# A change to a kernel

A Trainium2 kernel in Tile for eight cores. Each change is traced through the code before it is run; then its result is given, and at the end why.

## The inputs

From the reference program:

~~~python
kernel_name = 'mk_prb_d1_jaxref_r8_792660'
~~~

The reference program's inputs, by name, type and shape, before any split over the cores:

~~~text
L0_attn_resid: bfloat16 [4, 1024, 256]
L0_attn_norm_w: bfloat16 [256]
L0_attn_skip_w: bfloat16 [512, 256]
L0_attn_in_w: bfloat16 [512, 256]
L0_attn_conv_w: bfloat16 [512, 4]
L0_attn_conv_b: bfloat16 [512]
L0_attn_wd1: bfloat16 [128, 512]
L0_attn_wd2: bfloat16 [512, 128]
L0_attn_wd2_b: bfloat16 [512]
L0_attn_wB: bfloat16 [16, 512]
L0_attn_wC: bfloat16 [16, 512]
L0_attn_A_log: bfloat16 [512, 16]
L0_attn_W_D: bfloat16 [512]
L0_attn_out_w: bfloat16 [256, 512]
L0_ffn_Wr: bfloat16 [256, 8]
L0_ffn_W1: bfloat16 [8, 256, 512]
L0_ffn_V1: bfloat16 [8, 256, 512]
L0_ffn_W2: bfloat16 [8, 512, 256]
~~~

## The kernel

This version passes the check below.

~~~python
import concourse.bass as bass
import concourse.tile as tile
from concourse import mybir
from concourse.libnrt import PhysicalAddress, get_dma_mask_from_physical, logical_to_physical_core_id
F32 = mybir.dt.float32
BF16 = mybir.dt.bfloat16
U32 = mybir.dt.uint32
I32 = mybir.dt.int32
ACT = mybir.ActivationFunctionType
ALU = mybir.AluOpType
AX = mybir.AxisListType
ET = mybir.EngineType
L = 1024
D = 256
E = 512
EH = 256
N = 16
NE = 8
FF = 512
EPS = 1e-5
CHUNKS = [(0, 256), (256, 512), (768, 256)]
NCH = len(CHUNKS)
NG = 4
NB = 15
def input_shard_spec():
    return {
        "L0_attn_resid": (("core_a", "core_b"), None, None),
        "L0_attn_skip_w": ("hbm", None),
        "L0_attn_wd2": ("hbm", None),
        "L0_attn_wd2_b": ("hbm",),
        "L0_attn_A_log": ("hbm", None),
        "L0_attn_W_D": ("hbm",),
    }
def kernel(tc, ins, outs):
    from contextlib import ExitStack
    with ExitStack() as st:
        _body(tc, ins, outs, st)
def _body(tc, ins, outs, st):
    nc = tc.nc
    out = outs[0]
    x_in = ins["L0_attn_resid"]
    pid = nc.partition_id()
    j = pid % 2
    def pool(name, bufs=1):
        return st.enter_context(tc.sbuf_pool(name=name, bufs=bufs))
    def psum(name, bufs):
        return st.enter_context(tc.psum_pool(name=name, bufs=bufs))
    cp = pool("const")
    sm = pool("small", 1)
    dap = pool("dap", 10)
    hp = pool("hp", 4)
    hpp = pool("hpp", 5)
    mp = pool("moe", 3)
    slp = pool("slp", 6)
    xsp = pool("xsp", 2)
    wep = pool("wep", 4)
    cbp = pool("cbp", 5)
    dgp = pool("dgp", 10)
    dr = st.enter_context(tc.tile_pool(name="dram", bufs=1, space=bass.MemoryType.DRAM))
    ps_mm = psum("psmm", 3)
    ps_b = psum("psb", 3)
    ps_y = psum("psy", 1)
    yrecv = [cp.tile([128, 2, n // 2], BF16, name=f"yrecv{c}") for c, (t0, n) in enumerate(CHUNKS)]
    gath = [dr.tile([8, n // 2, D], BF16, name=f"gath{c}") for c, (t0, n) in enumerate(CHUNKS)]
    ident = cp.tile([128, 128], BF16, name="ident")
    zero = cp.tile([128, 512], BF16, name="zero")
    nc.vector.memset(zero[:], 0.0)
    nc.gpsimd.memset(ident[:], 1.0)
    nc.gpsimd.affine_select(out=ident[:], in_=ident[:], compare_op=ALU.is_equal, fill=0.0,
                            base=0, pattern=[[-1, 128]], channel_multiplier=1)
    cc = st.enter_context(tc.collective(
        replica_groups=[list(range(8))],
        shared_outs=[t[:] for t in yrecv] + [t[:] for t in gath],
        sems=2 * NCH))
    st.enter_context(tc.manual_schedule(engines={ET.PE, ET.Activation, ET.DVE, ET.Pool}))
    def ctile(shape, dt, name):
        return cp.tile(shape, dt, name=name)
    dma = nc.sync.dma_start
    adma = nc.scalar.dma_start
    xa = ctile([128, 8, D], BF16, "xa")
    xv = x_in[0].rearrange("(i p) d -> p i d", p=128)
    inw = ctile([128, 4, D], BF16, "inw")
    nw = ctile([128, 2], BF16, "nw")
    cw = ctile([128, 4, 4], BF16, "cw")
    alog = ctile([128, 2, N], BF16, "alog")
    cb = ctile([128, 4], BF16, "cb")
    wd1 = ctile([128, E], BF16, "wd1")
    wbc = ctile([32, E], BF16, "wbc")
    wd2 = ctile([128, 2, 128], BF16, "wd2")
    wd2b = ctile([128, 2], BF16, "wd2b")
    skw = ctile([128, 2, D], BF16, "skw")
    wD = ctile([128, 2], BF16, "wD")
    xo = ctile([128, 4, D], BF16, "xo")
    wr = ctile([128, 2, NE], BF16, "wr")
    outw = ctile([128, 2, E], BF16, "outw")
    dma(out=xa[:, 0:2, :], in_=xv[:, 0:2, :])
    adma(out=inw[:], in_=ins["L0_attn_in_w"].rearrange("(i p) d -> p i d", p=128))
    dma(out=cw[:], in_=ins["L0_attn_conv_w"].rearrange("(i p) k -> p i k", p=128))
    adma(out=alog[:], in_=ins["L0_attn_A_log"].rearrange("(i p) n -> p i n", p=128))
    dma(out=nw[:], in_=ins["L0_attn_norm_w"].rearrange("(k p) -> p k", p=128))
    dma(out=wd1[:], in_=ins["L0_attn_wd1"][:, :])
    dma(out=wbc[0:16, :], in_=ins["L0_attn_wB"][:, :])
    dma(out=wbc[16:32, :], in_=ins["L0_attn_wC"][:, :])
    dma(out=wd2[:], in_=ins["L0_attn_wd2"].rearrange("(i p) r -> p i r", p=128))
    dma(out=cb[:], in_=ins["L0_attn_conv_b"].rearrange("(i p) -> p i", p=128))
    dma(out=xa[:, 2:8, :], in_=xv[:, 2:8, :])
    dma(out=wd2b[:], in_=ins["L0_attn_wd2_b"].rearrange("(i p) -> p i", p=128))
    for c, (t0, n) in enumerate(CHUNKS):
        k = n // 256
        i0 = t0 // 256
        dma(out=xo[:, i0:i0 + k, :],
            in_=x_in[0, bass.ds(j * (n // 2) + t0, n // 2), :].rearrange("(i p) d -> p i d", p=128))
    dma(out=skw[:], in_=ins["L0_attn_skip_w"].rearrange("(i p) d -> p i d", p=128))
    dma(out=wD[:], in_=ins["L0_attn_W_D"].rearrange("(i p) -> p i", p=128))
    dma(out=wr[:], in_=ins["L0_ffn_Wr"].rearrange("(k p) e -> p k e", p=128))
    dma(out=outw[:], in_=ins["L0_attn_out_w"].rearrange("(i p) e -> p i e", p=128))
    dcw = ctile([128, 4, 4, 128], BF16, "dcw")
    def prep_dcw():
        for i in range(4):
            nc.gpsimd.affine_select(out=dcw[:, i, :, :], in_=cw[:, i, :].unsqueeze(2).to_broadcast([128, 4, 128]),
                                    compare_op=ALU.is_equal, fill=0.0, base=0, pattern=[[0, 4], [-1, 128]], channel_multiplier=1)
    irep = ctile([128, 128, NG], BF16, "irep")
    def prep_irep():
        nc.gpsimd.memset(irep[:], 1.0)
        nc.gpsimd.affine_select(out=irep[:], in_=irep[:], compare_op=ALU.is_equal, fill=0.0,
                                base=0, pattern=[[-1, 128], [0, NG]], channel_multiplier=1)
    ones = ctile([128, 128], BF16, "ones")
    nc.vector.memset(ones[:], 1.0)
    iota8 = ctile([128, 4, 8], F32, "iota8")
    thr = ctile([128, NE, 4], F32, "thr")
    iob = ctile([1, NB, NE], F32, "iob")
    tri = ctile([128, 128], BF16, "tri")
    def prep_router():
        for e in range(8):
            nc.gpsimd.memset(iota8[:, :, e:e + 1], float(e))
        for k in range(4):
            nc.gpsimd.memset(thr[:, :, k:k + 1], 128.0 * k + 0.5)
        for k in range(NB):
            nc.gpsimd.memset(iob[:, k:k + 1, :], k + 0.5)
        nc.gpsimd.memset(tri[:], 1.0)
        nc.gpsimd.affine_select(out=tri[:], in_=tri[:], compare_op=ALU.is_gt, fill=0.0,
                                base=0, pattern=[[1, 128]], channel_multiplier=-1)
    xs_d = dr.tile([NB * 128, D], BF16, name="xs_d")
    y_d = dr.tile([NB * 128, D], BF16, name="y_d")
    fill = []
    ZW = 1032
    zd = dr.tile([8, 128 * ZW], BF16, name="zd")
    def fill_zd(q):
        dma(out=zd[2 * q:2 * q + 2, :].rearrange("a f -> (a f)").rearrange("(p f) -> p f", p=128).rearrange("p (k f) -> p k f", f=344),
            in_=zero[:, 0:344].unsqueeze(1).to_broadcast([128, 6, 344]))
    def fill_xs():
        fill.append(dma(out=xs_d[:].rearrange("(b p) d -> p b d", p=128),
                        in_=zero[:, 0:D].unsqueeze(1).to_broadcast([128, NB, D])))
    xin = ctile([128, 4, 3 + L], BF16, "xin")
    nc.gpsimd.memset(xin[:, :, 0:3], 0.0)
    rot = {"k": 0, "seq": [(ps_mm, "mm")] * 3 + [(ps_y, "py1")]}
    def banks(*seq):
        rot["seq"] = list(seq)
    def bank():
        rot["k"] += 1
        return rot["seq"][rot["k"] % len(rot["seq"])]
    def mm512():
        p, tag = bank()
        return p.tile([128, 512], F32, name="mm", tag=tag)
    def mmb():
        p, tag = bank()
        return p.tile([128, 1024], BF16, name="mmb", tag=tag)
    pw = ps_y.tile([128, 512], F32, name="pw", tag="py0")
    def warm(k):
        for _ in range(k):
            nc.tensor.matmul(pw[:], lhsT=zero[:, 0:128], rhs=zero[:], start=True, stop=True)
    warm(9)
    negA = ctile([128, 2, N], F32, "negA")
    def prep_negA():
        nc.scalar.activation(negA[:], alog[:], ACT.Exp)
        nc.vector.tensor_scalar(negA[:], negA[:], -1.0, None, op0=ALU.mult)
    mva = ctile([128, 8, 2], F32, "mva")
    s12 = ctile([128, 8], F32, "s12")
    rnT = ctile([128, 2, L], BF16, "rnT")
    rn = xa
    def stats(mv, xt, i):
        stt = sm.tile([128, nc.vector.BN_STATS_DIM], F32, name=f"bnst{i % 2}")
        nc.vector.bn_stats(stt[:], xt[:, i, :])
        nc.vector.bn_aggr(mv[:, i, :], stt[:])
    def front_stats(b0, b1):
        for i in range(b0, b1):
            stats(mva, xa, i)
    mhalf = ctile([128, 8], F32, "mhalf")
    nc.gpsimd.memset(mhalf[:], -0.5)
    def rsqrt(dst, var, scale, eps):
        nc.vector.tensor_scalar(dst, var, scale, eps, op0=ALU.mult, op1=ALU.add)
        nc.gpsimd.tensor_tensor(dst, dst, mhalf[:, 0:dst.shape[1]], op=ALU.pow)
    def front_sd(b0, b1):
        rsqrt(s12[:, b0:b1], mva[:, b0:b1, 1], 1.0 + EPS, EPS * EPS)
    def front_rn(b0, b1):
        for i in range(b0, b1):
            nc.vector.tensor_scalar(rn[:, i, :], xa[:, i, :], mva[:, i, 0:1], s12[:, i:i + 1],
                                    op0=ALU.subtract, op1=ALU.mult)
    def front_ln_b(b0, b1):
        pt = mmb()
        w = (b1 - b0) * 128
        for kk in range(2):
            for i in range(b0, b1):
                o = kk * w + (i - b0) * 128
                nc.tensor.transpose(pt[:, o:o + 128], rn[:, i, kk * 128:(kk + 1) * 128], ident[:])
        src = pt[:, 0:2 * w].rearrange("p (k t) -> p k t", k=2)
        if b0 in (0, 2):
            nc.vector.tensor_copy(rnT[:, :, b0 * 128:b1 * 128], src)
        else:
            nc.scalar.copy(rnT[:, :, b0 * 128:b1 * 128], src)
    nwf = ctile([128, 2], F32, "nwf")
    cbf = ctile([128, 4], F32, "cbf")
    wd2bf = ctile([128, 2], F32, "wd2bf")
    inwT = ctile([128, 2, E], BF16, "inwT")
    skwT = ctile([128, 2, EH], BF16, "skwT")
    wd1T = ctile([128, 4, 128], BF16, "wd1T")
    wbcT = ctile([128, 4, 32], BF16, "wbcT")
    wd2T = ctile([128, EH], BF16, "wd2T")
    dwD = ctile([128, 2, 128], BF16, "dwD")
    def prep_inw():
        for kk in range(2):
            pt = mmb()
            for i in range(4):
                nc.tensor.transpose(pt[:, i * 128:(i + 1) * 128], inw[:, i, kk * 128:(kk + 1) * 128], ident[:])
            if kk == 0:
                nc.scalar.activation(inwT[:, kk, :], pt[:, 0:512], ACT.Copy, scale=nwf[:, kk:kk + 1])
            else:
                nc.vector.tensor_scalar(inwT[:, kk, :], pt[:, 0:512], nwf[:, kk:kk + 1], None, op0=ALU.mult)
    def prep_wd():
        pt = mmb()
        for i in range(4):
            nc.tensor.transpose(pt[:, i * 128:(i + 1) * 128], wd1[:, i * 128:(i + 1) * 128], ident[:])
            nc.tensor.transpose(pt[:, 512 + i * 32:512 + (i + 1) * 32], wbc[:, i * 128:(i + 1) * 128], ident[0:32, 0:32])
        nc.vector.tensor_copy(wd1T[:].rearrange("p i r -> p (i r)"), pt[:, 0:512])
        nc.vector.tensor_copy(wbcT[:].rearrange("p i r -> p (i r)"), pt[:, 512:640])
        pt = mmb()
        for i in range(2):
            nc.tensor.transpose(pt[:, i * 128:(i + 1) * 128], wd2[:, i, :], ident[:])
        nc.vector.tensor_copy(wd2T[:], pt[:, 0:256])
        nc.vector.tensor_copy(cbf[:], cb[:])
        nc.vector.tensor_copy(wd2bf[:], wd2b[:])
        nc.gpsimd.affine_select(out=dwD[:], in_=wD[:].unsqueeze(2).to_broadcast([128, 2, 128]),
                                compare_op=ALU.is_equal, fill=0.0, base=0, pattern=[[0, 2], [-1, 128]], channel_multiplier=1)
    def prep_skip():
        pt = mmb()
        for kk in range(2):
            for i in range(2):
                nc.tensor.transpose(pt[:, (2 * kk + i) * 128:(2 * kk + i + 1) * 128],
                                    skw[:, i, kk * 128:(kk + 1) * 128], ident[:])
        for kk in range(2):
            nc.scalar.activation(skwT[:, kk, :], pt[:, kk * 256:256 + kk * 256], ACT.Copy, scale=nwf[:, kk:kk + 1])
    carry = ctile([128, N, 2], F32, "carry")
    cdram = dr.tile([N, L], BF16, name="cdram")
    ctt = ctile([16, 512], BF16, "ctt")
    class Front:
        pass
    ft = {}
    def ftile(c, shape, dt, name):
        key = (name, c % 2)
        if key not in ft:
            ft[key] = pool(f"ft_{name}{c % 2}")
        return ft[key].tile(shape, dt, name=f"{name}{c % 2}")
    def front_steps(c):
        t0, n = CHUNKS[c]
        nb = n // 128
        fr = Front()
        fr.c = c
        steps = []
        evac = nc.vector.tensor_copy if c == 0 else nc.scalar.copy
        meng = nc.gpsimd if c == 2 else nc.vector
        def alloc():
            fr.xc = ftile(c, [128, 4, n], BF16, "xc")
            fr.g = ftile(c, [128, 2, n], BF16, "g")
            fr.r = ftile(c, [128, n], BF16, "r")
            fr.dl = ftile(c, [128, 2, n], F32, "dl")
            fr.ct = ctt[:, 0:n]
            fr.cbc = []
            fr.dg = []
            fr.bn = ftile(c, [128, nb, N], BF16, "bn")
            fr.u = ftile(c, [128, 2, n], BF16, "u")
            fr.uT = ftile(c, [128, nb, EH], BF16, "uT")
        def inproj(i):
            if i == 0:
                alloc()
            p = mm512()
            for kk in range(2):
                nc.tensor.matmul(p[:, 0:n], lhsT=inwT[:, kk, i * 128:(i + 1) * 128], rhs=rnT[:, kk, t0:t0 + n],
                                 start=kk == 0, stop=kk == 1)
            if c == 0 and i % 2 == 0:
                nc.vector.tensor_copy(xin[:, i, 3 + t0:3 + t0 + n], p[:, 0:n])
            else:
                nc.scalar.copy(xin[:, i, 3 + t0:3 + t0 + n], p[:, 0:n])
        def conv(i):
            p = mm512()
            for k in range(4):
                nc.tensor.matmul(p[:, 0:n], lhsT=dcw[:, i, k, :], rhs=xin[:, i, t0 + k:t0 + k + n],
                                 start=k == 0, stop=k == 3)
            nc.scalar.activation(fr.xc[:, i, :], p[:, 0:n], ACT.Silu, bias=cbf[:, i:i + 1])
        def skip(i):
            p = mm512()
            for kk in range(2):
                nc.tensor.matmul(p[:, 0:n], lhsT=skwT[:, kk, i * 128:(i + 1) * 128], rhs=rnT[:, kk, t0:t0 + n],
                                 start=kk == 0, stop=kk == 1)
            nc.scalar.activation(fr.g[:, i, :], p[:, 0:n], ACT.Silu)
        def rproj():
            p = mm512()
            for i in range(4):
                nc.tensor.matmul(p[:, 0:n], lhsT=wd1T[:, i, :], rhs=fr.xc[:, i, :], start=i == 0, stop=i == 3)
            evac(fr.r[:], p[:, 0:n])
        def cproj():
            p = mm512()
            for i in range(4):
                nc.tensor.matmul(p[0:16, 0:n], lhsT=wbcT[:, i, 16:32], rhs=fr.xc[:, i, :], start=i == 0, stop=i == 3)
            evac(fr.ct, p[0:16, 0:n])
            dma(out=cdram[:, t0:t0 + n], in_=fr.ct)
            for k in range(N // NG):
                t = cbp.tile([128, NG, n], BF16, name="cbc")
                dma(out=t[:], in_=cdram[k * NG:(k + 1) * NG, t0:t0 + n].unsqueeze(0).to_broadcast([128, NG, n]))
                fr.cbc.append(t)
        def bproj():
            fr.pbn = p = mm512()
            for b in range(nb):
                for i in range(4):
                    nc.tensor.matmul(p[:, b * 16:(b + 1) * 16], lhsT=fr.xc[:, i, b * 128:(b + 1) * 128],
                                     rhs=wbcT[:, i, 0:16], start=i == 0, stop=i == 3)
        def bevac():
            nc.vector.tensor_copy(fr.bn[:].rearrange("p b n -> p (b n)"), fr.pbn[:, 0:nb * 16])
        def delta(i):
            p = mm512()
            nc.tensor.matmul(p[:, 0:n], lhsT=wd2T[:, i * 128:(i + 1) * 128], rhs=fr.r[:], start=True, stop=True)
            nc.scalar.activation(fr.dl[:, i, :], p[:, 0:n], ACT.Softplus, bias=wd2bf[:, i:i + 1])
        def umul():
            for i in range(2):
                meng.tensor_mul(fr.u[:, i, :], fr.dl[:, i, :], fr.xc[:, bass.ds(j * 2 + i, 1), :].rearrange("p a t -> p (a t)"))
        def mkdg(k):
            if c > 0:
                if k == 0:
                    dma(out=zd[0:2 * nb, :].rearrange("q (t w) -> t q w", w=ZW)[:, :, 0:8],
                        in_=fr.bn[:].rearrange("p b (h n) -> p (b h) n", h=2))
                if k < 2:
                    ts = []
                    for b in range(nb):
                        t = dgp.tile([128, 128, 8], BF16, name="dg")
                        dma(out=t[:], in_=zd[2 * b + k, 0:128 * 1024].rearrange("(p t n) -> p t n", p=128, n=8))
                        ts.append(t)
                    fr.dg.append(ts)
                return
            t = dgp.tile([128, nb, 128, NG], BF16, name="dg")
            shp = [128, nb, 128, NG]
            nc.vector.tensor_tensor(t[:], irep[:].unsqueeze(1).to_broadcast(shp),
                                    fr.bn[:, :, k * NG:(k + 1) * NG].unsqueeze(2).to_broadcast(shp), op=ALU.mult)
            fr.dg.append(t)
        def utr():
            pt = mmb()
            for b in range(nb):
                for i in range(2):
                    nc.tensor.transpose(pt[:, b * 256 + i * 128:b * 256 + (i + 1) * 128],
                                        fr.u[:, i, b * 128:(b + 1) * 128], ident[:])
            if c == 0:
                nc.vector.tensor_copy(fr.uT[:].rearrange("p b e -> p (b e)"), pt[:, 0:nb * 256])
            else:
                nc.scalar.copy(fr.uT[:].rearrange("p b e -> p (b e)"), pt[:, 0:nb * 256])
        pre = [lambda i=i: inproj(i) for i in range(4)]
        silu = [lambda i=i: conv(i) for i in range(4)] + [lambda: skip(0), lambda: skip(1)]
        post = [rproj, lambda: delta(0), lambda: delta(1), cproj, (bproj, bevac), lambda: mkdg(0), umul, utr]
        if c == 0:
            post = [rproj, (bproj, bevac), lambda: mkdg(0), lambda: delta(0), lambda: delta(1), umul, utr, cproj]
        fr.mkdg = mkdg
        return fr, pre, silu, post
    y2s = [ctile([128, 2, 2, n // 2], BF16, f"y2_{c}") for c, (t0, n) in enumerate(CHUNKS)]
    class Scan:
        def __init__(self, fr, dve_q=()):
            self.fr = fr
            self.dve_q = dve_q
            self.das = {}
            self.next_exp = 0
            self.qs = {}
            self.pbs = {}
            self.acc_done = 0
            self.py = []
        def exps(self, upto, most=99, least=-1):
            n = CHUNKS[self.fr.c][1]
            while self.next_exp <= min(2 * upto + 1, 2 * N - 1) and (most > 0 or self.next_exp <= least):
                p, i = self.next_exp // 2, self.next_exp % 2
                if n == 512 or i == 0:
                    self.dat = dap.tile([128, 512], F32, name="da")
                da = self.dat[:] if n == 512 else self.dat[:, i * n:(i + 1) * n]
                nc.scalar.activation(da, self.fr.dl[:, i, :], ACT.Exp, scale=negA[:, i, p:p + 1])
                self.das[p, i] = da
                self.next_exp += 1
                most -= 1
        def dbx(self, k):
            if k in self.pbs or k >= 2 * N:
                return
            fr = self.fr
            n = CHUNKS[fr.c][1]
            p = k // 2
            pb = ps_b.tile([128, 512], F32, name="pb")
            for o, kk in ((0, k),) if n == 512 else ((0, 2 * p), (n, 2 * p + 1)):
                i = kk % 2
                for b in range(n // 128):
                    nc.tensor.matmul(pb[:, o + b * 128:o + (b + 1) * 128], lhsT=fr.uT[:, b, i * 128:(i + 1) * 128],
                                     rhs=fr.dg[p // NG][:, b, :, p % NG] if fr.c == 0 else fr.dg[p // 8][b][:, :, p % 8],
                                     start=True, stop=True)
                self.pbs[kk] = pb[:, o:o + n]
        def scan(self, k):
            fr = self.fr
            c = fr.c
            n = CHUNKS[c][1]
            p, i = k // 2, k % 2
            if i == 0:
                self.h = hpp.tile([128, 2, n], BF16, name="h")
            da = self.das.pop((p, i))
            nc.vector.tensor_tensor_scan(self.h[:, i, :], da, self.pbs[k],
                                         0.0 if c == 0 else carry[:, p, i:i + 1], ALU.mult, ALU.add)
            if i == 1:
                if p % NG == 1 and p // NG + 1 < N // NG:
                    fr.mkdg(p // NG + 1)
                h = self.h
                q = hp.tile([128, 2, n], BF16, name="q")
                eng = nc.vector if p in self.dve_q else nc.gpsimd
                eng.tensor_tensor(q[:], h[:], fr.cbc[p // NG][:, p % NG:p % NG + 1, :].to_broadcast([128, 2, n]), op=ALU.mult)
                if c < NCH - 1:
                    nc.gpsimd.tensor_copy(carry[:, p, :], h[:, :, n - 1])
                self.qs[p] = q
        def accum(self, upto):
            fr = self.fr
            n = CHUNKS[fr.c][1]
            xo_ = [fr.xc[:, bass.ds(j * 2 + i, 1), :].rearrange("p a t -> p (a t)") for i in range(2)]
            while self.acc_done <= min(upto, N - 1):
                p = self.acc_done
                last = p == N - 1
                if p == 0:
                    if n == 512:
                        ys = [ps_y.tile([128, 512], F32, name="py", tag=f"py{i}") for i in range(2)]
                        self.py = [y[:] for y in ys]
                        for i in range(2):
                            nc.tensor.matmul(self.py[i], lhsT=dwD[:, i, :], rhs=xo_[i], start=True, stop=False)
                    else:
                        y = ps_y.tile([128, 512], F32, name="py", tag="py0")
                        self.py = [y[:, 0:n], y[:, n:2 * n], y[:]]
                        nc.tensor.matmul(y[:], lhsT=zero[:, 0:128], rhs=zero[:], start=True, stop=False)
                        for i in range(2):
                            nc.tensor.matmul(self.py[i], lhsT=dwD[:, i, :], rhs=xo_[i], start=False, stop=False)
                q = self.qs.pop(p)
                if n == 512:
                    for i in range(2):
                        nc.tensor.matmul(self.py[i], lhsT=ident[:], rhs=q[:, i, :], start=False, stop=last)
                else:
                    nc.tensor.matmul(self.py[2], lhsT=ident[:], rhs=q[:].rearrange("p i t -> p (i t)"), start=False, stop=last)
                if last:
                    for i in range(2):
                        nc.vector.tensor_tensor(y2s[fr.c][:, :, i, :], self.py[i].rearrange("p (h t) -> p h t", h=2),
                                                fr.g[:, i, :].rearrange("p (h t) -> p h t", h=2), op=ALU.mult)
                self.acc_done += 1
    res = ctile([128, 4, D], F32, "res")
    wts = ctile([128, 2, 4], F32, "wts")
    posu = ctile([128, 4, 2], I32, "posu")
    blk = ctile([1, NB], I32, "blk")
    xn = ctile([128, 4, D], BF16, "xn")
    mvo = ctile([128, 4, 2], F32, "mvo")
    s1o = ctile([128, 4], F32, "s1o")
    onesf = ctile([128, NE], F32, "onesf")
    nc.gpsimd.memset(onesf[:], 1.0)
    def moe_ln():
        for o, k, n in ((0, 1, 1), (2, 2, 2), (6, 1, 1)):
            d = {0: 0, 2: 1, 6: 3}[o]
            nc.vector.tensor_copy(mvo[:, d:d + n, :], mva[:, bass.ds(j * k + o, n), :])
        rsqrt(s1o[:], mvo[:, :, 1], 1.0, EPS)
    xrT = inw[:].rearrange("p (k i) d -> p k (i d)", k=2)
    lg = ctile([128, 4, NE], F32, "lg")
    ex = ctile([128, 4, NE], F32, "ex")
    scattered = []
    def after(a, b):
        tc.add_manual_dep(a.ins, b.ins.name, mybir.DependencyInfo(mybir.DependencyClass.Sync, mybir.DependencyReason.DATA),
                          reason="rows written at run-time places")
    def moe_units():
        mv, s1 = mvo, s1o
        bc = [128, 4, NE]
        t_ = {k: sm.tile([128, 4, NE], F32, name=k) for k in ("lgt", "ng", "m8", "idf", "ka", "kb", "ta", "tb", "pos")}
        idx = sm.tile([128, 4, 8], U32, name="idx")
        s_ = {k: sm.tile([128, 4], F32, name=k) for k in ("a1", "b1", "mx", "sums")}
        hot = sm.tile([128, 4, NE], BF16, name="hot")
        pr = sm.tile([128, 5, NE], F32, name="pr")
        gt = sm.tile([128, NE, 4], F32, name="gt")
        nbl = sm.tile([128, NE], F32, name="nbl")
        bend = sm.tile([128, NE], F32, name="bend")
        bst = sm.tile([128, NE], F32, name="bst")
        posf = sm.tile([128, 4, 2], F32, name="posf")
        ge = sm.tile([1, NB, NE], F32, name="ge")
        blf = sm.tile([1, NB], F32, name="blf")
        pc = sm.tile([128, 5, NE], F32, name="pc")
        pp = {}
        v = nc.vector
        def tr(dst, src, eng):
            pt = mmb()
            for kk in range(2):
                for i in range(4):
                    nc.tensor.transpose(pt[:, kk * 512 + i * 128:kk * 512 + (i + 1) * 128],
                                        src[:, i, kk * 128:(kk + 1) * 128], ident[:])
            eng(dst, pt[:].rearrange("p (k t) -> p k t", k=2))
        def u_xn():
            for i in range(4):
                v.tensor_scalar(xn[:, i, :], xo[:, i, :], mv[:, i, 0:1], s1[:, i:i + 1],
                                        op0=ALU.subtract, op1=ALU.mult)
        def u_res():
            v.tensor_scalar(s_["a1"][:], s1[:], 1.0, None, op0=ALU.add)
            v.tensor_mul(s_["b1"][:], mv[:, :, 0], s1[:])
            v.tensor_scalar(s_["b1"][:], s_["b1"][:], -1.0, None, op0=ALU.mult)
        def u_res2(i):
            nc.gpsimd.tensor_scalar(res[:, i, :], xo[:, i, :], s_["a1"][:, i:i + 1], s_["b1"][:, i:i + 1],
                                    op0=ALU.mult, op1=ALU.add)
        def u_logits():
            p = mm512()
            for kk in range(2):
                nc.tensor.matmul(p[:, 32:40], lhsT=ones[:], rhs=wr[:, kk, :], start=kk == 0, stop=kk == 1)
            for i in range(4):
                for kk in range(2):
                    nc.tensor.matmul(p[:, i * 8:(i + 1) * 8], lhsT=xrT[:, kk, i * 128:(i + 1) * 128], rhs=wr[:, kk, :],
                                     start=kk == 0, stop=kk == 1)
            pp["l"] = p
        def u_logits2():
            v.tensor_copy(pc[:].rearrange("p a e -> p (a e)"), pp["l"][:, 0:40])
        def maxes():
            for i in range(4):
                v.max(t_["m8"][:, i, :], t_["ng"][:, i, :])
        def idxs():
            for i in range(4):
                v.max_index(idx[:, i, :], t_["m8"][:, i, :], t_["ng"][:, i, :])
        def onehots():
            v.tensor_tensor(t_["ka"][:], iota8[:], t_["idf"][:, :, 0:1].to_broadcast(bc), op=ALU.is_equal)
            v.tensor_tensor(t_["kb"][:], iota8[:], t_["idf"][:, :, 1:2].to_broadcast(bc), op=ALU.is_equal)
        def ranks():
            p = mm512()
            for i in range(5):
                k = min(i, 3) + (i < 4)
                for a in range(k if i < 4 else 4):
                    nc.tensor.matmul(p[:, i * 8:(i + 1) * 8], lhsT=tri[:] if a == i else ones[:], rhs=hot[:, a, :],
                                     start=a == 0, stop=a == (k if i < 4 else 4) - 1)
            pp["r"] = p
        def ranks2():
            v.tensor_copy(pr[:].rearrange("p a e -> p (a e)"), pp["r"][:, 0:40])
        def scatter(i, k):
            d = nc.gpsimd.indirect_dma_start(out=xs_d[:], out_offset=bass.IndirectOffsetOnAxis(ap=posu[:, i, k:k + 1], axis=0),
                                             in_=xn[:, i, :], in_offset=None)
            for o in scattered:
                tc.declare_no_dep(d.ins, o.ins, reason="different rows")
            after(d, fill[0])
            scattered.append(d)
        return [
            u_xn, lambda: tr(xrT, xo, nc.scalar.copy), u_logits, u_logits2,
            lambda: v.tensor_tensor(t_["lgt"][:], pc[:, 4:5, :].to_broadcast(bc), mv[:, :, 0:1].to_broadcast(bc), op=ALU.mult),
            lambda: v.tensor_sub(t_["lgt"][:], pc[:, 0:4, :], t_["lgt"][:]),
            lambda: v.tensor_tensor(lg[:], t_["lgt"][:], s1[:].unsqueeze(2).to_broadcast(bc), op=ALU.mult),
            lambda: v.reduce_max(s_["mx"][:], lg[:], axis=AX.X),
            lambda: v.tensor_sub(lg[:], lg[:], s_["mx"][:].unsqueeze(2).to_broadcast(bc)),
            lambda: nc.scalar.activation(ex[:], lg[:], ACT.Exp),
            lambda: v.tensor_scalar(t_["ng"][:], ex[:], -1.0, None, op0=ALU.mult),
            maxes, idxs,
            lambda: v.tensor_copy(t_["idf"][:], idx[:]),
            onehots,
            lambda: v.tensor_add(hot[:], t_["ka"][:], t_["kb"][:]),
            ranks, ranks2,
            lambda: v.tensor_tensor(gt[:], pr[:, 4, :].unsqueeze(2).to_broadcast([128, NE, 4]), thr[:], op=ALU.is_gt),
            lambda: v.reduce_sum(nbl[:], gt[:], axis=AX.X),
            lambda: v.tensor_tensor_scan(bend[:], onesf[:], nbl[:], 0.0, ALU.mult, ALU.add),
            lambda: v.tensor_sub(bst[:], bend[:], nbl[:]),
            lambda: v.scalar_tensor_tensor(t_["pos"][:], bst[:].unsqueeze(1).to_broadcast(bc), 128.0, pr[:, 0:4, :],
                                           op0=ALU.mult, op1=ALU.add),
            lambda: v.tensor_mul(t_["ta"][:], t_["ka"][:], t_["pos"][:]),
            lambda: v.tensor_mul(t_["tb"][:], t_["kb"][:], t_["pos"][:]),
            lambda: v.reduce_sum(posf[:, :, 0], t_["ta"][:], axis=AX.X),
            lambda: v.reduce_sum(posf[:, :, 1], t_["tb"][:], axis=AX.X),
            lambda: v.tensor_copy(posu[:], posf[:]),
            lambda: v.tensor_tensor(ge[:], iob[:], bend[0:1, :].unsqueeze(1).to_broadcast([1, NB, NE]), op=ALU.is_gt),
            lambda: v.reduce_sum(blf[:], ge[:], axis=AX.X),
            lambda: v.tensor_scalar(blk[:], blf[:], float(NE - 1), None, op0=ALU.min),
            lambda: v.tensor_mul(t_["ta"][:], t_["ka"][:], ex[:]),
            lambda: v.tensor_mul(t_["tb"][:], t_["kb"][:], ex[:]),
            lambda: v.reduce_sum(wts[:, 0, :], t_["ta"][:], axis=AX.X),
            lambda: v.reduce_sum(wts[:, 1, :], t_["tb"][:], axis=AX.X),
            lambda: v.tensor_add(s_["sums"][:], wts[:, 0, :], wts[:, 1, :]),
            lambda: v.reciprocal(s_["sums"][:], s_["sums"][:]),
            lambda: v.tensor_mul(wts[:], wts[:], s_["sums"][:].unsqueeze(1).to_broadcast([128, 2, 4])),
        ], [lambda i=i, k=k: scatter(i, k) for k in range(2) for i in range(4)], [u_res] + [lambda i=i: u_res2(i) for i in range(4)]
    xTs = {}
    yg = ctile([128, 4, 2, D], BF16, "yg")
    def gather_in(g):
        k = min(4, NB - 4 * g)
        xsb = xsp.tile([128, 4, D], BF16, name="xsb")
        def load():
            d = dma(out=xsb[:, 0:k, :], in_=xs_d[g * 512:g * 512 + k * 128, :].rearrange("(b p) d -> p b d", p=128))
            for o in scattered:
                after(d, o)
        def tr():
            pt = mmb()
            for b in range(k):
                for kk in range(2):
                    o = b * 256 + kk * 128
                    nc.tensor.transpose(pt[:, o:o + 128], xsb[:, b, kk * 128:(kk + 1) * 128], ident[:])
            xTs[g] = xsp.tile([128, 4, 2, 128], BF16, name="xT")
            nc.scalar.copy(xTs[g][:, 0:k, :, :].rearrange("p b k t -> p (b k t)"), pt[:, 0:k * 256])
        return load, tr
    class Block:
        def __init__(self, b):
            self.b = b
        def load_up(self):
            self.e = e = nc.sync.value_load(blk[0:1, self.b:self.b + 1], min_val=0, max_val=NE - 1)
            self.w1 = wep.tile([128, 2, FF], BF16, name="w1")
            dma(out=self.w1[:], in_=ins["L0_ffn_W1"][bass.ds(e, 1)].rearrange("e (k p) f -> p (e k) f", p=128))
        def load_gate(self):
            self.v1 = wep.tile([128, 2, FF], BF16, name="v1")
            dma(out=self.v1[:], in_=ins["L0_ffn_V1"][bass.ds(self.e, 1)].rearrange("e (k p) f -> p (e k) f", p=128))
        def load_down(self):
            self.w2 = wep.tile([128, 4, D], BF16, name="w2")
            dma(out=self.w2[:], in_=ins["L0_ffn_W2"][bass.ds(self.e, 1)].rearrange("e (k p) d -> p (e k) d", p=128))
        def load(self):
            self.load_up()
            self.load_gate()
            self.load_down()
        def ahead(self):
            return B[self.b + 4:self.b + 5]
        def mms(self, w):
            p = mm512()
            for f in range(4):
                for kk in range(2):
                    nc.tensor.matmul(p[:, f * 128:(f + 1) * 128], lhsT=w[:, kk, f * 128:(f + 1) * 128],
                                     rhs=xTs[self.b // 4][:, self.b % 4, kk, :], start=kk == 0, stop=kk == 1)
            return p
        def up(self):
            p = self.mms(self.w1)
            self.sl = slp.tile([128, 512], BF16, name="sl")
            nc.scalar.activation(self.sl[:], p[:], ACT.Silu)
            for n in self.ahead():
                n.load_up()
        def gate_a(self):
            self.p2 = self.mms(self.v1)
            for n in self.ahead():
                n.load_gate()
        def gate_b(self):
            self.hid = mp.tile([128, 512], BF16, name="hid")
            nc.vector.tensor_tensor(self.hid[:], self.p2[:], self.sl[:], op=ALU.mult)
        def down(self):
            b = self.b
            p = mm512()
            for f in range(4):
                nc.tensor.matmul(p[:, 0:D], lhsT=self.hid[:, f * 128:(f + 1) * 128], rhs=self.w2[:, f, :],
                                 start=f == 0, stop=f == 3)
            for n in self.ahead():
                n.load_down()
            ysb = mp.tile([128, D], BF16, name="ysb")
            nc.scalar.copy(ysb[:], p[:, 0:D])
            dma(out=y_d[b * 128:(b + 1) * 128, :], in_=ysb[:])
    def gather_out(i, k):
        nc.gpsimd.indirect_dma_start(out=yg[:, i, k, :], out_offset=None, in_=y_d[:],
                                     in_offset=bass.IndirectOffsetOnAxis(ap=posu[:, i, k:k + 1], axis=0))
    def weigh(i):
        for k in range(2):
            nc.scalar.activation(yg[:, i, k, :], yg[:, i, k, :], ACT.Copy, scale=wts[:, k, i:i + 1])
    outwT = ctile([128, 4, D], BF16, "outwT")
    def outw_prep():
        pt = mmb()
        for i in range(4):
            for dd in range(2):
                nc.tensor.transpose(pt[:, i * 256 + dd * 128:i * 256 + (dd + 1) * 128],
                                    outw[:, dd, i * 128:(i + 1) * 128], ident[:])
        nc.scalar.copy(outwT[:].rearrange("p i d -> p (i d)"), pt[:])
    fins = [ctile([128, n // 256, D], BF16, f"fin{c}") for c, (t0, n) in enumerate(CHUNKS)]
    def final(c, t):
        t0, n = CHUNKS[c]
        p = mm512()
        for k in range(2):
            nc.tensor.matmul(p[:, 0:D], lhsT=ident[:], rhs=yg[:, t0 // 256 + t, k, :], start=k == 0, stop=False)
        for i in range(2):
            nc.tensor.matmul(p[:, 0:D], lhsT=y2s[c][:, bass.ds(j, 1), i, t * 128:(t + 1) * 128].rearrange("p a t -> p (a t)"),
                             rhs=outwT[:, bass.ds(j * 2 + i, 1), :].rearrange("p a d -> p (a d)"), start=False, stop=False)
        for i in range(2):
            nc.tensor.matmul(p[:, 0:D], lhsT=yrecv[c][:, i, t * 128:(t + 1) * 128],
                             rhs=outwT[:, bass.ds(j * -2 + (2 + i), 1), :].rearrange("p a d -> p (a d)"),
                             start=False, stop=i == 1)
        nc.vector.tensor_add(fins[c][:, t, :], p[:, 0:D], res[:, t0 // 256 + t, :])
    def place(arm, r):
        base = arm.logical - arm.logical % 8
        ph = logical_to_physical_core_id(base + r, arm.node_id_4, trn_type="TRN2")
        pa = PhysicalAddress.from_phys(ph)
        return pa.pnc, arm.pa.rid, get_dma_mask_from_physical(int(arm) % 128, ph)
    def exchange_y(c):
        for arm in tc.SwitchCoreId([ET.Pool], n=256):
            me = arm.logical % 8
            pnc, rid, mask = place(arm, me ^ 1)
            cc.remote_dma(yrecv[c][:], y2s[c][:, 1 - me % 2, :, :], remote_sem=cc.sems[c], pid=pnc, routing_id=rid,
                          dma_engine_mask=mask)
    def recv_y(c):
        cc.wait_inc(cc.sems[c], 16, acquire=[yrecv[c][:]])
    def send_final(cs):
        for arm in tc.SwitchCoreId([ET.Pool, ET.SP], n=256):
            me = arm.logical % 8
            pnc, rid, mask = place(arm, 0)
            tot = sum(bin(get_dma_mask_from_physical(
                logical_to_physical_core_id(arm.logical - me + r, arm.node_id_4, trn_type="TRN2"), int(arm) % 128)).count("1")
                for r in range(8))
            for c in cs:
                cc.remote_dma(gath[c][me].rearrange("(i p) d -> p i d", p=128), fins[c][:], remote_sem=cc.sems[NCH + c], pid=pnc, routing_id=rid,
                              dma_engine_mask=mask)
            if me == 0:
                for c in cs:
                    cc.wait_inc(cc.sems[NCH + c], tot, acquire=[gath[c][:]])
                    t0, n = CHUNKS[c]
                    q = n // 128
                    dma(out=out[:, t0:t0 + n, :].rearrange("b (p q) d -> b p (q d)", q=q),
                        in_=gath[c][:].rearrange("(b r) (p q) d -> b (r p) (q d)", r=2, q=q))
    def emit(steps):
        for s in steps:
            for v in s if isinstance(s, tuple) else (s,):
                v()
    def run(sc, plan, windows, depth, cap=3, lag=3):
        at = {}
        for lo, step, units in plan:
            for k, u in enumerate(units):
                for d, v in enumerate(u if isinstance(u, tuple) else (u,)):
                    at.setdefault(min(int(lo + k * step + 1e-6) + d, 2 * N - 1), []).append(v)
        for s in range(2 * N):
            if not any(a < s < b for a, b in windows):
                sc.exps(s // 2 + depth, cap, s + 2)
            for k in range(3):
                sc.dbx(s + k)
            sc.scan(s)
            for u in at.get(s, []):
                u()
            if s % 2 == 1:
                sc.accum(s // 2 - lag)
    front_stats(0, 2)
    front_sd(0, 2)
    nc.vector.tensor_copy(nwf[:], nw[:])
    prep_dcw()
    prep_irep()
    prep_router()
    prep_negA()
    front_rn(0, 2)
    prep_inw()
    warm(8)
    front_ln_b(0, 2)
    fr0, pre, silu, post = front_steps(0)
    fr1, pre1, silu1, post1 = front_steps(1)
    mu, scat, u_res = moe_units()
    emit(pre)
    prep_wd()
    front_stats(2, 4)
    emit(silu[:4])
    emit(post)
    sc0 = Scan(fr0, (11, 13))
    sc0.exps(3)
    B = [Block(b) for b in range(NB)]
    G = [gather_in(g) for g in range(4)]
    def ups(*bs):
        return [B[b].up for b in bs]
    def gates(*bs):
        return [(B[b].gate_a, B[b].gate_b) for b in bs]
    def downs(*bs):
        return [B[b].down for b in bs]
    def loads(*bs):
        return [B[b].load for b in bs]
    sc1 = Scan(fr1, (15,))
    NP = len(mu) - 10
    run(sc0, [
        (0, 1, [lambda: (front_stats(4, 6), front_sd(2, 6)), lambda: (front_stats(6, 8), front_sd(6, 8)),
                lambda: front_rn(2, 4), lambda: (front_ln_b(2, 4), front_rn(4, 6)),
                lambda: (front_ln_b(4, 6), moe_ln(), fill_xs()), lambda: front_rn(6, 8)]),
        (6, 2, [lambda q=q: fill_zd(q) for q in range(4)]),
        (5, 1, pre1),
        (3, 1, mu[1:2]),
        (8, 1, mu[:1]),
        (8, 1, [prep_skip]),
        (5, 1, mu[2:3]),
        (6, 0.45, mu[3:NP]),
        (12, 1, silu[4:] + silu1),
        (20, 0.5, [post1[0], post1[4]]),
        (21, 0, [post1[1], post1[2]]),
        (22, 1, [post1[k] for k in (6, 7, 5, 3)]),
        (18, 1.7, scat),
        (18, 0.8, mu[NP:]),
        (28, 1, loads(0, 1, 2, 3)),
        (30, 1, [lambda: sc1.exps(1)]),
    ], [(12, 22)], 9, 4)
    fr2, pre2, silu2, post2 = front_steps(2)
    banks((ps_mm, "mm"))
    sc2 = Scan(fr2, (2, 4, 14, 15))
    run(sc1, [
        (0, 1, [G[0][0], G[1][0]]),
        (0, 1, [lambda: front_ln_b(6, 8)] + pre2),
        (4, 1, [lambda: sc0.accum(15), lambda: exchange_y(0)]),
        (5, 0.7, silu2),
        (6, 1, [G[0][1], G[2][0]]),
        (7, 1, ups(0, 1, 2, 3)),
        (10, 1, gates(0, 1, 2, 3)),
        (10, 1, post2[:1]),
        (11, 0, post2[1:3]),
        (12, 1, post2[6:] + post2[4:5]),
        (12, 1, downs(0, 1, 2, 3)),
        (12, 1, [G[1][1], G[3][0], lambda: recv_y(0)]),
        (13, 3, u_res),
        (15, 1, ups(4, 5, 6, 7, 8)),
        (16, 1, [G[2][1]]),
        (18, 1, gates(4, 5, 6, 7, 8)),
        (20, 1, downs(4, 5, 6, 7, 8)),
        (21, 1, [G[3][1]]),
        (23, 1, ups(9, 10, 11, 12, 13, 14)),
        (25, 1, gates(9, 10, 11, 12, 13, 14)),
        (27, 1, downs(9, 10, 11, 12, 13, 14)),
        (28, 1, [post2[3], post2[5]]),
        (28, 1, [lambda: sc2.exps(2), lambda: sc2.exps(4), lambda: sc2.exps(5), lambda: sc2.exps(6)]),
    ], [(4, 12), (14, 20), (22, 29)], 4)
    banks((ps_mm, "mm"), (ps_mm, "mm"), (ps_mm, "mm"), (ps_y, "py1"))
    run(sc2, [
        (1, 1, [lambda i=i, k=k: gather_out(i, k) for i in range(4) for k in range(2)]),
        (3, 1, [lambda: sc1.accum(15), lambda: exchange_y(1), outw_prep]),
        (9, 1, [lambda i=i: weigh(i) for i in range(4)]),
        (13, 1, [lambda: final(0, 0)]),
        (15, 1, [lambda: recv_y(1), lambda: final(1, 0), lambda: final(1, 1), lambda: send_final([0, 1])]),
    ], [], 9, 4)
    sc2.accum(15)
    exchange_y(2)
    recv_y(2)
    final(2, 0)
    send_final([2])
~~~

## The check

Each version is built for the chip and then run in the instruction-level simulator with its race detector on. The run must end, and the outputs must be finite and agree with the reference within bounds. A version can fail by a data race, a semaphore race, a deadlock, NaN or inf, wrong values, a read of memory that it has not written, or a refusal by the build. The simulator fills memory that was never written with NaN and refuses most reads of bytes that still belong to an earlier tile. Tile gives a tile its slot at its first write; tiles of one tag take their slots in the order in which the code first writes them, while other ready work may be reordered; a deadlock over slots is found when the kernel is built.

## Change 1, to the kernel above

~~~diff
--- before.py
+++ after.py
@@ -774,50 +774,54 @@
         (5, 1, mu[2:3]),
         (6, 0.45, mu[3:NP]),
         (12, 1, silu[4:] + silu1),
-        (20, 0.5, [post1[0], post1[4]]),
-        (21, 0, [post1[1], post1[2]]),
-        (22, 1, [post1[k] for k in (6, 7, 5, 3)]),
+        (20, 1, [post1[0], post1[4][0]]),
+        (22, 0, [post1[1], post1[2]]),
+        (23, 1, [post1[4][1], post1[5], post1[6], post1[7], post1[3]]),
         (18, 1.7, scat),
         (18, 0.8, mu[NP:]),
         (28, 1, loads(0, 1, 2, 3)),
         (30, 1, [lambda: sc1.exps(1)]),
-    ], [(12, 22)], 9, 4)
+    ], [(12, 23)], 9, 4)
     fr2, pre2, silu2, post2 = front_steps(2)
     banks((ps_mm, "mm"))
     sc2 = Scan(fr2, (2, 4, 14, 15))
     run(sc1, [
         (0, 1, [G[0][0], G[1][0]]),
         (0, 1, [lambda: front_ln_b(6, 8)] + pre2),
-        (4, 1, [lambda: sc0.accum(15), lambda: exchange_y(0)]),
-        (5, 0.7, silu2),
-        (6, 1, [G[0][1], G[2][0]]),
-        (7, 1, ups(0, 1, 2, 3)),
-        (10, 1, gates(0, 1, 2, 3)),
+        (5, 1, [lambda: sc0.accum(15), lambda: exchange_y(0)]),
+        (5, 0.8, silu2),
+        (8, 1, [G[0][1], G[2][0]]),
+        (9, 1, ups(0, 1, 2)),
         (10, 1, post2[:1]),
-        (11, 0, post2[1:3]),
-        (12, 1, post2[6:] + post2[4:5]),
-        (12, 1, downs(0, 1, 2, 3)),
-        (12, 1, [G[1][1], G[3][0], lambda: recv_y(0)]),
-        (13, 3, u_res),
-        (15, 1, ups(4, 5, 6, 7, 8)),
-        (16, 1, [G[2][1]]),
-        (18, 1, gates(4, 5, 6, 7, 8)),
-        (20, 1, downs(4, 5, 6, 7, 8)),
-        (21, 1, [G[3][1]]),
-        (23, 1, ups(9, 10, 11, 12, 13, 14)),
-        (25, 1, gates(9, 10, 11, 12, 13, 14)),
-        (27, 1, downs(9, 10, 11, 12, 13, 14)),
-        (28, 1, [post2[3], post2[5]]),
-        (28, 1, [lambda: sc2.exps(2), lambda: sc2.exps(4), lambda: sc2.exps(5), lambda: sc2.exps(6)]),
-    ], [(4, 12), (14, 20), (22, 29)], 4)
-    banks((ps_mm, "mm"), (ps_mm, "mm"), (ps_mm, "mm"), (ps_y, "py1"))
+        (12, 0, post2[1:3]),
+        (12, 1, gates(0, 1, 2)),
+        (13, 1, [lambda: recv_y(0), post2[4][0], post2[6], post2[4][1], post2[7], post2[5]]),
+        (14, 1, downs(0, 1, 2)),
+        (15, 1, [G[1][1], G[3][0]]),
+        (17, 1, ups(3, 4, 5, 6)),
+        (18, 3, u_res),
+        (19, 1, gates(3, 4, 5, 6)),
+        (21, 1, downs(3, 4, 5, 6)),
+        (23, 1, [G[2][1]]),
+        (25, 1, ups(7, 8, 9, 10)),
+        (27, 1, gates(7, 8, 9, 10)),
+        (29, 1, downs(7, 8)),
+        (28, 1, post2[3:4]),
+        (29, 1, [lambda: sc2.exps(2), lambda: sc2.exps(4), lambda: sc2.exps(6)]),
+        (31, 1, [lambda: sc2.dbx(0)]),
+    ], [(4, 13), (16, 21), (24, 30)], 4)
     run(sc2, [
-        (1, 1, [lambda i=i, k=k: gather_out(i, k) for i in range(4) for k in range(2)]),
-        (3, 1, [lambda: sc1.accum(15), lambda: exchange_y(1), outw_prep]),
-        (9, 1, [lambda i=i: weigh(i) for i in range(4)]),
-        (13, 1, [lambda: final(0, 0)]),
-        (15, 1, [lambda: recv_y(1), lambda: final(1, 0), lambda: final(1, 1), lambda: send_final([0, 1])]),
-    ], [], 9, 4)
+        (0, 1, downs(9, 10)),
+        (1, 1, [G[3][1]]),
+        (3, 1, [lambda: (sc1.accum(15), banks((ps_mm, "mm"), (ps_mm, "mm"), (ps_mm, "mm"), (ps_y, "py1"))), lambda: exchange_y(1), outw_prep]),
+        (4, 1, ups(11, 12, 13, 14)),
+        (6, 1, gates(11, 12, 13, 14)),
+        (9, 1, downs(11, 12, 13, 14)),
+        (13, 1, [lambda i=i, k=k: gather_out(i, k) for i in range(4) for k in range(2)]),
+        (16, 1, [lambda: recv_y(1)]),
+        (20, 1, [lambda i=i: weigh(i) for i in range(4)]),
+        (24, 1, [lambda: final(0, 0), lambda: final(1, 0), lambda: final(1, 1), lambda: send_final([0, 1])]),
+    ], [(3, 8)], 9, 4)
     sc2.accum(15)
     exchange_y(2)
     recv_y(2)
~~~

### Trace

1. Hunks in order.
 - sc0 plan: `post1[4]` is split into bproj at 21 and bevac at 23. The deltas move to 22, umul, utr and cproj to 25–27, mkdg(0) stays at 24, and the window becomes (12,23). Touches tags mm/py1, dg, cbc, `zd`.
 - sc1 plan: `sc0.accum(15)` moves 4→5 and exchange_y(0) 5→6. The blocks regroup as 0–2, 3–6, 7–10. The c=2 post steps are reordered, the windows change, and `sc2.dbx(0)` is added at 31. Touches mm, q, da, pb, xsb/xT, hid, sl, w1/v1/w2.
 - sc2 plan: downs 9–10 and blocks 11–14 move here. `banks(...)` with py1 moves into the lambda at 3. gather_out goes to 13–20, recv_y(1) to 16, weigh to 20–23, the finals and send to 24–27. Window (3,8) is new.

2. sc0 split. For c=1, `post` keeps the form `[rproj, delta0, delta1, cproj, (bproj, bevac), mkdg0, umul, utr]`, so `post1[4][0]` is bproj and `[1]` is bevac. pbn is held from s=21 to 23. Only delta0 and delta1 call `bank()` between, and silu1 ended at 19. Three mm slots and py1 cover three tiles. bevac at 23 writes `fr.bn` before mkdg(0) at 24 reads it, and umul at 25 precedes utr at 26. Closed.

3. sc0 da tiles. exps(3) leaves next_exp 8. Cap 4 and depth 9 give 12, 16, 20, 22, 24 at s=0..4, then 26, 28, 30, 32 at s=6, 8, 10, 12. All 32 exist before the window's first skipped step, 13, so moving its end changes nothing.

4. cbc has 5 slots. cproj of c=1 at 27 wants four. The c=0 tiles 0..2 were last read by q11 (s=23), leaving cbc[3]: 4+1=5. For c=2 at s=28 of sc1 the same count holds. dg has 10 slots: c=0 uses 4 and c=1 first uses 4. At s=3 of sc1 four more replace sc0's. c=2's two at s=18 make 8+2=10. They fit.

5. q slots (hp, 4). After sc0, q13, q14 and q15 are unread. sc1's q0 at s=1 takes the fourth. q1 (s=3) and q2 (s=5, inside `sc.scan(s)`) are written in code before the moved `sc0.accum(15)`. Does Pool, held at q1, close a cycle?
 - PE up to that point runs `front_ln_b(6, 8)` and inproj (both evacuated by ACT) and dbx(0..7). dbx(7) needs pb4 freed by scan 4.
 - Scans 4 and 5 write h2, with h1 still held: well inside hpp's 5. They read carry[:, 2], copied during sc0.
 - da 12 and 13 come from ACT after scans 2 and 3.
 - None of these wait on Pool work after q1, and q13..q15 precede q1. PE reaches the accum and frees three slots. No cycle.

6. py0/py1. sc1.accum(0) runs at s=7 (7//2−3=0), after sc0.accum(15) at 5 has its DVE reads queued. Reuse of fr0's storage: `xc` is rewritten by conv(0) at s=5, but fr0.xc was last read at p=0 of sc0's accum. `g` is rewritten by skip(0) at 8, after accum's read at 5. Closed.

7. sc1 exps, n=512, one tile each, 10 slots. sc1.exps(1) leaves next 4. s=0..4 give 7, 10, 12, 12, 14, so at s=4 tiles 4..13 live: 10. Steps 5..12 are skipped and pop at most 12. s=13 gives 17, s=14 20, s=15 23, s=16 26 (tiles 16..25: 10). Steps 17..20 are skipped. s=21 gives 29 and s=22 32 (22..31: 10). No `das.pop` misses. sc2.exps at 29..31 adds 3, 5, 7 tiles as sc1's last two drain.

8. sc1's mm slots, only three, with pbn held 14–16. In code order: s=14 gate_b1, gate_a2 (X), bproj (Y), down0 (Z). s=15 gate_b2 reads X, umul, down1, G[1] transpose. s=16 bevac, down2. down1 and the transpose can use X and Z. X's reader gate_b2 and Z's `nc.scalar.copy` both stand earlier. Even if the transpose were given Y, it would wait on DVE's bevac. Before that, scan 16 needs pb16 from dbx at s=14 and da 16 from s=13, neither behind the transpose. No cycle. bevac 16, utr 17, mkdg 18 follow their producers bproj 14 and umul 15.

9. MoE blocks. Ups, gates and downs each cover 0–2, 3–6, 7–10, 11–14, so all 15 blocks run once.
 - xT (2 slots): G[1] at 15 precedes up(4) at 18. G[2] at 23 follows gate_a(3) at 19. G[3] at sc2 s=1 follows gate_a(7) at 27. Up(12) is at sc2 s=5.
 - xsb: the G[2] load at 9 follows the transpose at 8, and the G[3] load at 16 follows the one at 15.
 - hid (3): in sc2, gate_b 11, 12, 13 at 7, 8, 9, then down11 at 9 before gate_b14 at 10. Three at most. At the sc1 end only 9 and 10 are live.
 - w1/v1/w2 (4): `ahead()` loads b+4 after block b's matmuls; load_gate and load_down use `e` set by the earlier load_up. sl peaks below 6.

10. `sc2.dbx(0)` at 31 stands after scan 31, so ps_b has free slots. uT (17) and dg[0] (18) exist. It fills pbs[0] and pbs[1], and dbx in sc2 skips both.

11. sc2. Steps 0–2 use mm alone: down9, down10, G[3] transpose. `(sc1.accum(15), banks(...))` evaluates both, so py1 enters rotation only after sc1's y read is queued. sc2.accum(0) at s=7 takes py0. exps: next 14, then 18, 20, 22 at s=0..2 (p 1..10: 10 tiles). Steps 4–7 are skipped but need only 7. s=8 reaches 26, s=9 28, s=10 30, s=12 32, at ten tiles.

12. Could gather_out read unwritten `y_d`? down14 at s=12 writes the last 128 rows, the gathers begin at 13, and `in_=y_d[:]` names the whole tile, so Tile orders them. down14 needs nothing from later Pool work. The last gather (3,1) is at 20, and weigh(3) at 23. `outwT` (5), `res` (last u_res2 at 30 of sc1) and yrecv[1] (recv at 16) precede the finals at 24–26.

13. Cross-core. send_final at 27 makes core 0's Pool wait for eight sends. Each core sends [0,1] before needing y chunk 2, so no core needs core 0's exchange_y(2) to send. q14 and q15 are on DVE (`Scan(fr2, (2, 4, 14, 15))`). recv_y(0) at 13 follows exchange at 6, and recv_y(1) at 16 follows exchange at 4. The semaphores are one per chunk and unchanged.

14. Weighing. No step leaves a fault. The riskiest points are q1 and q2 queued on Pool ahead of `sc0.accum(15)`, closed because PE, DVE and ACT reach that accum without later Pool work, and pbn held across down0/down1, closed by gate_b2 and down0's copy freeing two slots. The forecast is a pass, with a residual risk of a slot deadlock.

Verdict before the run: it passes the check (chance of passing: 86 in 100).

### Result

The version passed the check.

## Why change 1 passed

A near version deadlocked:

~~~text
concourse.bass_interp.DeadlockException: Deadlock detected!
Tile mm_2399 (needed by I-2400, InstMatmult from kernel.py::647) is waiting for a slot of tag 'py1' of pool 'psy' (bufs=1); all of that tag's slots are held by py_1537.
Tile q_2449 (needed by I-2450, InstTensorTensor from kernel.py::422) is waiting for a slot of tag 'q' (without tag= or offset=, a tile's tag is its name) of pool 'hp' (bufs=4); all of that tag's slots are held by q_2196, q_2298, q_2368, q_2413.
[cut]
~~~

From that version to this one:

~~~diff
--- before.py
+++ after.py
@@ -811,9 +811,8 @@
         (31, 1, [lambda: sc2.dbx(0)]),
     ], [(4, 13), (16, 21), (24, 30)], 4)
-    banks((ps_mm, "mm"), (ps_mm, "mm"), (ps_mm, "mm"), (ps_y, "py1"))
     run(sc2, [
         (0, 1, downs(9, 10)),
         (1, 1, [G[3][1]]),
-        (3, 1, [lambda: sc1.accum(15), lambda: exchange_y(1), outw_prep]),
+        (3, 1, [lambda: (sc1.accum(15), banks((ps_mm, "mm"), (ps_mm, "mm"), (ps_mm, "mm"), (ps_y, "py1"))), lambda: exchange_y(1), outw_prep]),
         (4, 1, ups(11, 12, 13, 14)),
         (6, 1, gates(11, 12, 13, 14)),
~~~

PE's order is the written order here (`tc.manual_schedule` lists `ET.PE`), and psy has one slot per tag. sc1 has n=512, so its `py0` and `py1` stay occupied until `sc1.accum(15)`, a unit at s=3 of sc2. Its last accumulation inside `run` reaches only p=12.

The change moves `downs(9, 10)` and `G[3][1]` to s=0 and 1, ahead of that accumulation. The near version put `(ps_y, "py1")` into the rotation before `run(sc2)`. There mm_2399, likely down(9) by its place before q_2413, waits for `py1` held by py_1537. The matmuls that would finish that y stand behind it on PE.

The q line agrees: at s=3 the four slots are likely q13, q14, q15 of sc1 and q0 of sc2, so q1 waits for the same accumulation.

The passing version calls `banks(...)` inside the lambda, after `sc1.accum(15)`; earlier units draw only `mm`. In the kernel before the change, the early `banks` call was harmless because the first bank use in sc2 was `outw_prep` at s=5, after the accumulation at s=3. The deciding rule comes from the code; the message confirms it.

On a chip. No chip run of this version is shown, and a pass in the simulator leaves that open.

The trace in hindsight. The forecast was right. Step 11 decided it: "py1 enters rotation only after sc1's y read is queued".

Step 13 is false in "makes core 0's Pool wait for eight sends". By default `cc.wait_inc` executes nothing; the later read of `gath[c]`, an SP DMA, waits, and `[0, 1]` means sixteen sends, eight per chunk. Its "one per chunk" holds for the exchange of y alone: `sems=2 * NCH` gives each chunk a second one for the final sends. In step 11 "at ten tiles" fails for s=8, where p=4..12 is nine. In step 7 "adds 3, 5, 7 tiles" gives running totals: the three calls add 3, 2 and 2.

Step 14 ranks q1/q2 and pbn first and omits the bank switch that the near version broke. The pass settles its "residual risk of a slot deadlock" for this build. Step 8's "even if the transpose were given Y" covers an unknown slot choice.

To carry over. When matmul work moves ahead of an accumulation that finishes late, check every PSUM tag in the rotation at that point: a tag whose slots are all still held by that accumulation deadlocks an in-order PE that draws from it.
